# Layer-0 graph projection folds the layer norm into its weights, with reordered start-up loads and score shift

A Trainium2 kernel in Tile, reviewed for correctness before it was run.

## The reference

~~~python
import numpy as np
import jax
import jax.numpy as jnp
def _softmax(x, axis=-1):
    return jax.nn.softmax(x, axis=axis)
def _gelu(x):
    return jax.nn.gelu(x, approximate=True)
def _silu(x):
    return jax.nn.silu(x)
def _sigmoid(x):
    return jax.nn.sigmoid(x)
def _layernorm(x, axis=-1, eps=1e-5):
    m = jnp.mean(x, axis=axis, keepdims=True)
    v = jnp.var(x, axis=axis, keepdims=True)
    return (x - m) / jnp.sqrt(v + eps)
def _scatter_add(tgt, idx, src, axis=0):
    return tgt.at[idx].add(src)
def _segment_sum(src, seg, n):
    return jax.ops.segment_sum(src, seg, n)
kernel_name = 'mk_adj_ffn_d2_adj_256_772a80'
def setup_inputs(seed: int = 0):
    np.random.seed(seed)
    _w = jnp.asarray
    def _rec_inputs():
        import jax
        import jax.numpy as jnp
        _gk = jax.random.key(seed)
        x = -0.0005207 + 1.001 * jax.random.normal(jax.random.fold_in(_gk, 1), (3327, 256), jnp.float32)
        _a = jax.random.bernoulli(jax.random.fold_in(_gk, 2), 0.00480914, (3327, 3327))
        _a = jnp.logical_or(_a, jnp.swapaxes(_a, -1, -2))
        _a = jnp.logical_or(_a, jnp.eye(3327, dtype=bool))
        adj = _a.astype(jnp.int32)
        return x, adj
    x, adj = _rec_inputs()
    def _L0_gnn_setup():
        import jax, jax.numpy as jnp
        import numpy as np
        N, IN_DIM, OUT_DIM, HEADS = (8192, 256, 256, 2)
        C = OUT_DIM // HEADS
        ALPHA = 0.2
        NEG = -9000000000000000.0
        key = jax.random.key(seed)
        ks = jax.random.split(key, 9)
        h = jax.random.normal(ks[0], (N, IN_DIM), dtype=jnp.float32)
        adj = jax.random.randint(ks[1], (N, N), 0, 2, dtype=jnp.int32)
        def xav(k, shape):
            fan_in, fan_out = (shape[1], shape[0])
            s = 1.414 * np.sqrt(6.0 / (fan_in + fan_out))
            return jax.random.uniform(k, shape, jnp.float32, -s, s)
        W1 = xav(ks[2], (HEADS * C, IN_DIM))
        W2 = xav(ks[3], (HEADS * C, IN_DIM))
        W3 = xav(ks[4], (HEADS * C, IN_DIM))
        b1 = jnp.zeros((HEADS * C,), jnp.float32)
        b2 = jnp.zeros((HEADS * C,), jnp.float32)
        b3 = jnp.zeros((HEADS * C,), jnp.float32)
        sa = 1.414 * np.sqrt(6.0 / (HEADS + 2 * C))
        a = jax.random.uniform(ks[5], (HEADS, 2 * C), jnp.float32, -sa, sa)
        return {'h': h, 'adj': adj, 'W1': W1, 'b1': b1, 'W2': W2, 'b2': b2, 'W3': W3, 'b3': b3, 'a': a}
    _L0_gnn_all = _L0_gnn_setup()
    _L0_gnn_in = {k: v for k, v in _L0_gnn_all.items() if k in ('W1', 'b1', 'W2', 'b2', 'W3', 'b3', 'a', )}
    del _L0_gnn_all
    def _L0_ffn_setup():
        import jax, jax.numpy as jnp
        import numpy as np
        D_MODEL = 256
        N_EXPERTS = 16
        HIDDEN = 512
        SCALE = 0.02
        key = jax.random.key(seed)
        ks = jax.random.split(key, 5)
        x = jax.random.normal(ks[0], (4, 8192, D_MODEL), dtype=jnp.float32)
        gate_w = jax.random.normal(ks[1], (D_MODEL, N_EXPERTS), dtype=jnp.float32) * SCALE
        gate_b = jnp.zeros((N_EXPERTS,), dtype=jnp.float32)
        w1 = jax.random.normal(ks[2], (N_EXPERTS, D_MODEL, HIDDEN), dtype=jnp.float32) * SCALE
        w2 = jax.random.normal(ks[3], (N_EXPERTS, D_MODEL, HIDDEN), dtype=jnp.float32) * SCALE
        w3 = jax.random.normal(ks[4], (N_EXPERTS, HIDDEN, D_MODEL), dtype=jnp.float32) * SCALE
        return {'x': x, 'gate_w': gate_w, 'gate_b': gate_b, 'w1': w1, 'w2': w2, 'w3': w3}
    _L0_ffn_all = _L0_ffn_setup()
    _L0_ffn_in = {k: v for k, v in _L0_ffn_all.items() if k in ('gate_w', 'gate_b', 'w1', 'w2', 'w3', )}
    del _L0_ffn_all
    def _L1_gnn_setup():
        import jax, jax.numpy as jnp
        import numpy as np
        N = 8192
        F_IN = 256
        F_OUT = 256
        ALPHA = 0.2
        NEG_BIG = -9000000000000000.0
        key = jax.random.key(seed)
        k1, k2, k3, k4 = jax.random.split(key, 4)
        h = jax.random.normal(k1, (N, F_IN), dtype=jnp.float32)
        adj = jax.random.randint(k2, (N, N), 0, 2, dtype=jnp.int32)
        W = jax.random.normal(k3, (F_IN, F_OUT), dtype=jnp.float32) * (1.414 / np.sqrt(F_IN))
        a = jax.random.normal(k4, (2 * F_OUT, 1), dtype=jnp.float32) * (1.414 / np.sqrt(2 * F_OUT))
        return {'h': h, 'adj': adj, 'W': W, 'a': a}
    _L1_gnn_all = _L1_gnn_setup()
    _L1_gnn_in = {k: v for k, v in _L1_gnn_all.items() if k in ('W', 'a', )}
    del _L1_gnn_all
    def _L1_ffn_setup():
        import jax, jax.numpy as jnp
        import numpy as np
        C = 256
        EPS = 1e-05
        N_ITERS = 30
        def _layernorm(x, w, bias):
            mu = jnp.mean(x, axis=-1, keepdims=True)
            var = jnp.mean(jnp.square(x - mu), axis=-1, keepdims=True)
            return (x - mu) * jax.lax.rsqrt(var + EPS) * w + bias
        key = jax.random.key(seed)
        kx, kw, kb, klw, klb = jax.random.split(key, 5)
        x = jax.random.normal(kx, (8, 2048, C), dtype=jnp.float32)
        bound = 1.0 / np.sqrt(C)
        W = jax.random.uniform(kw, (C, C), minval=-bound, maxval=bound, dtype=jnp.float32)
        b = jax.random.uniform(kb, (C,), minval=-bound, maxval=bound, dtype=jnp.float32)
        ln_w = jnp.ones((C,), dtype=jnp.float32)
        ln_b = jnp.zeros((C,), dtype=jnp.float32)
        return {'x': x, 'ln_w': ln_w, 'ln_b': ln_b, 'W': W, 'b': b}
    _L1_ffn_all = _L1_ffn_setup()
    _L1_ffn_in = {k: v for k, v in _L1_ffn_all.items() if k in ('ln_w', 'ln_b', 'W', 'b', )}
    del _L1_ffn_all
    return {
        "x": x,
        "adj": adj,
        "L0_gnn_W1": _L0_gnn_in["W1"],
        "L0_gnn_b1": _L0_gnn_in["b1"],
        "L0_gnn_W2": _L0_gnn_in["W2"],
        "L0_gnn_b2": _L0_gnn_in["b2"],
        "L0_gnn_W3": _L0_gnn_in["W3"],
        "L0_gnn_b3": _L0_gnn_in["b3"],
        "L0_gnn_a": _L0_gnn_in["a"],
        "L0_ffn_gate_w": _L0_ffn_in["gate_w"],
        "L0_ffn_gate_b": _L0_ffn_in["gate_b"],
        "L0_ffn_w1": _L0_ffn_in["w1"],
        "L0_ffn_w2": _L0_ffn_in["w2"],
        "L0_ffn_w3": _L0_ffn_in["w3"],
        "L1_gnn_W": _L1_gnn_in["W"],
        "L1_gnn_a": _L1_gnn_in["a"],
        "L1_ffn_ln_w": _L1_ffn_in["ln_w"],
        "L1_ffn_ln_b": _L1_ffn_in["ln_b"],
        "L1_ffn_W": _L1_ffn_in["W"],
        "L1_ffn_b": _L1_ffn_in["b"],
    }
def reference(x, adj, L0_gnn_W1, L0_gnn_b1, L0_gnn_W2, L0_gnn_b2, L0_gnn_W3, L0_gnn_b3, L0_gnn_a, L0_ffn_gate_w, L0_ffn_gate_b, L0_ffn_w1, L0_ffn_w2, L0_ffn_w3, L1_gnn_W, L1_gnn_a, L1_ffn_ln_w, L1_ffn_ln_b, L1_ffn_W, L1_ffn_b):
    import jax
    import jax.numpy as jnp
    def _L0_gnn_ref(h, adj, W1, b1, W2, b2, W3, b3, a):
        import jax, jax.numpy as jnp
        import numpy as np
        N, IN_DIM, OUT_DIM, HEADS = (8192, 256, 256, 2)
        C = OUT_DIM // HEADS
        ALPHA = 0.2
        NEG = -9000000000000000.0
        n = h.shape[0]
        W1h = (h @ W1.T + b1).reshape(n, HEADS, C)
        W2h = (h @ W2.T + b2).reshape(n, HEADS, C)
        W3h = (h @ W3.T + b3).reshape(n, HEADS, C)
        a1, a2 = (a[:, :C], a[:, C:])
        s1 = jnp.einsum('nhc,hc->nh', W1h, a1)
        s2 = jnp.einsum('nhc,hc->nh', W2h, a2)
        e = jax.nn.leaky_relu(s1[:, None, :] + s2[None, :, :], ALPHA)
        e = jnp.where(adj[:, :, None] == 1, e, NEG)
        att = jax.nn.softmax(e, axis=1)
        h_prime = jnp.einsum('ijh,jhc->ihc', att, W3h)
        return h_prime.reshape(n, HEADS * C)
    def _L0_ffn_ref(x, gate_w, gate_b, w1, w2, w3):
        import jax, jax.numpy as jnp
        import numpy as np
        D_MODEL = 256
        N_EXPERTS = 16
        HIDDEN = 512
        SCALE = 0.02
        n_experts = w1.shape[0]
        logits = jnp.einsum('bsd,de->bse', x, gate_w) + gate_b
        probs = jax.nn.softmax(logits, axis=-1)
        top_probs, top_idx = jax.lax.top_k(probs, 2)
        top_probs = top_probs / jnp.sum(top_probs, axis=-1, keepdims=True)
        dispatch = jnp.sum(jax.nn.one_hot(top_idx, n_experts, dtype=x.dtype) * top_probs[..., None], axis=-2)
        h1 = jnp.einsum('bsd,edh->bseh', x, w1)
        h2 = jnp.einsum('bsd,edh->bseh', x, w2)
        hidden = jax.nn.silu(h1) * h2
        expert_out = jnp.einsum('bseh,eho->bseo', hidden, w3)
        return jnp.einsum('bseo,bse->bso', expert_out, dispatch)
    def _L1_gnn_ref(h, adj, W, a):
        import jax, jax.numpy as jnp
        import numpy as np
        N = 8192
        F_IN = 256
        F_OUT = 256
        ALPHA = 0.2
        NEG_BIG = -9000000000000000.0
        wh = h @ W
        wh1 = wh @ a[:F_OUT, :]
        wh2 = wh @ a[F_OUT:, :]
        e = wh1 + wh2.T
        e = jnp.where(e > 0, e, ALPHA * e)
        e = jnp.where(adj > 0, e, NEG_BIG)
        attention = jax.nn.softmax(e, axis=-1)
        h_prime = attention @ wh
        return jax.nn.elu(h_prime)
    def _L1_ffn_ref(x, ln_w, ln_b, W, b):
        import jax, jax.numpy as jnp
        import numpy as np
        C = 256
        EPS = 1e-05
        N_ITERS = 30
        def _layernorm(x, w, bias):
            mu = jnp.mean(x, axis=-1, keepdims=True)
            var = jnp.mean(jnp.square(x - mu), axis=-1, keepdims=True)
            return (x - mu) * jax.lax.rsqrt(var + EPS) * w + bias
        def step(h, _):
            h = h + 0.01 * jnp.tanh(h)
            h = h * jax.nn.sigmoid(h)
            h = _layernorm(h, ln_w, ln_b)
            h = jnp.einsum('bsc,dc->bsd', h, W) + b
            return (h, None)
        x, _ = jax.lax.scan(step, x, None, length=N_ITERS)
        return x
    x = x + _L0_gnn_ref(_layernorm(x, axis=-1), adj, L0_gnn_W1, L0_gnn_b1, L0_gnn_W2, L0_gnn_b2, L0_gnn_W3, L0_gnn_b3, L0_gnn_a)
    x = x + _L0_ffn_ref((_layernorm(x, axis=-1))[None], L0_ffn_gate_w, L0_ffn_gate_b, L0_ffn_w1, L0_ffn_w2, L0_ffn_w3)[0]
    x = x + _L1_gnn_ref(_layernorm(x, axis=-1), adj, L1_gnn_W, L1_gnn_a)
    x = x + _L1_ffn_ref((_layernorm(x, axis=-1))[None], L1_ffn_ln_w, L1_ffn_ln_b, L1_ffn_W, L1_ffn_b)[0]
    return x
~~~

## The kernel before

This version passed the check below.

Parts that the change does not touch are left out, as marked.

~~~python
from collections import deque
from contextlib import ExitStack
from functools import partial
from itertools import cycle
import concourse.bass as bass
import concourse.tile as tile
from concourse import mybir
from concourse.masks import make_identity
from concourse._compat import with_exitstack
F32 = mybir.dt.float32
I32 = mybir.dt.int32
BF16 = mybir.dt.bfloat16
FP8 = mybir.dt.float8e4
AF = mybir.ActivationFunctionType
ALU = mybir.AluOpType
AX = mybir.AxisListType
PSUM = bass.MemoryType.PSUM
P = 128
ALPHA = 0.2
EPS = 1e-5
N_STEPS = 30
S = 100.0
G = 4
MOST = 6
@with_exitstack
def gat_moe_gat_recurrent_ffn(ctx: ExitStack, tc: tile.TileContext, a: dict, out: bass.AP):
    nc = tc.nc
    N, D = a["x"].shape
    KD = D // P
    NT = (N + P - 1) // P
    NP = NT * P
    PAIRS = NT // 2
    REST = N - 2 * P * (PAIRS - 1)
    assert NT % 2 == 0 and N == NP - 1
    E = a["gate_w"].shape[1]
    HID = a["w1"].shape[2]
    FH = HID // P
    assert D == 2 * P and KD == 2
    groups = [range(t, min(t + G, NT)) for t in range(0, NT, G)]
    groups0 = [range(0, 4), range(4, 10), range(10, 16), range(16, 22), range(22, 26)]
    groups1 = [range(max(t - 2, 0), t + 2) for t in range(0, NT, G)]
    groups2 = [range(t, min(t + 3, NT)) for t in range(0, NT, 3)]
    assert groups0[-1][-1] == NT - 1
    def rows(t):
        return P if t < NT - 2 else (REST + 1 - t % 2) // 2
    def spread(n):
        cut = n - n % 16
        return [r for r in ((0, cut), (cut, n)) if r[0] < r[1]]
    def every_partition(ap, n):
        return bass.AP(tensor=ap.tensor, offset=ap.offset, ap=[[0, P], [1, n]])
    const = ctx.enter_context(tc.tile_pool(name="const", bufs=1))
    small = ctx.enter_context(tc.tile_pool(name="small", bufs=4))
    state = ctx.enter_context(tc.tile_pool(name="state", bufs=1))
    x = state.tile([P, NT, D], F32, name="x")
    nc.vector.memset(x[:, NT - 1, :], 0.0)
    if REST < P:
        nc.vector.memset(x[:, NT - 2, :], 0.0)
    def move_pairs(dram, tile, c0, c1, into_dram):
        def move(dst, src):
            nc.sync.dma_start(*((dst, src) if into_dram else (src, dst)))
        full = min(c1, PAIRS - 1)
        if full > c0:
# ... lines 63 to 66 left out
        if c1 == PAIRS:
            base, last = (PAIRS - 1) * 2 * P, 2 * (PAIRS - 1 - c0)
            for r0, r1 in spread(REST // 2):
                move(
                    dram[base + 2 * r0 : base + 2 * r1, :].rearrange("(p b) d -> p (b d)", b=2),
                    tile[r0:r1, last : last + 2, :].rearrange("p b d -> p (b d)"),
                )
            if REST % 2:
                move(dram[base + REST - 1 : base + REST, :], tile[REST // 2 : REST // 2 + 1, last, :])
    for ts in groups:
        move_pairs(a["x"], x[:, ts[0] : ts[-1] + 1, :], ts[0] // 2, (ts[-1] + 1) // 2, False)
    ident = const.tile([P, P], F32, name="ident")
    make_identity(nc, ident)
    neg_half = const.tile([P, MOST], F32, name="neg_half")
    nc.vector.memset(neg_half, -0.5)
    real = const.tile([P, 1], F32, name="real")
    nc.gpsimd.iota(
        real, pattern=[[0, 1]], base=rows(NT - 1), channel_multiplier=-1, allow_small_or_imprecise_dtypes=True
    )
    nc.vector.tensor_scalar(real, real, 0.0, None, op0=ALU.is_gt)
    def inverse(src, scale=1.0):
        n = len(src)
        mv = small.tile([P, MOST, 2], F32, name="mv")
        for j in range(n):
            st = small.tile([P, 6], F32, name="st")
            nc.vector.bn_stats(st, src[j])
            nc.vector.bn_aggr(mv[:, j, :], st)
        ve = small.tile([P, MOST], F32, name="ve")
        nc.vector.tensor_scalar(ve[:, :n], mv[:, :n, 1], EPS, 1.0 / scale**2, op0=ALU.add, op1=ALU.mult)
        r = small.tile([P, MOST], F32, name="rstd")
        power = nc.gpsimd.tensor_tensor(r[:, :n], ve[:, :n], neg_half[:, :n], ALU.pow)
        return r, mv, power.ins
    def normalized(src, dst, scale=1.0):
        r, mv, power = inverse(src, scale)
        for j in range(len(src)):
            nc.vector.tensor_scalar(
                dst[j], src[j], mv[:, j, 0:1], r[:, j : j + 1], op0=ALU.subtract, op1=ALU.mult
            )
        return power
    def without_mean(wv, n_out, ones, p):
        for k in range(KD):
            nc.tensor.matmul(p[:, :n_out], lhsT=ones, rhs=wv[:, k, :], start=(k == 0), stop=(k == KD - 1))
        for k in range(KD):
            nc.vector.scalar_tensor_tensor(
                wv[:, k, :], p[:, :n_out], -1.0 / D, wv[:, k, :], op0=ALU.mult, op1=ALU.add
            )
    def turned(two, work, ps):
        pt = ps.tile([P, 2, KD, P], F32, name="bank")
        hT = work.tile([P, 2, KD, P], F32, name="hT")
        for j in range(2):
            for k in range(KD):
                nc.tensor.transpose(pt[:, j, k, :], two[:, j, k * P : (k + 1) * P], ident)
        nc.scalar.copy(hT, pt)
        return hT
    def project(groups, wv, n_out, finish, work, ps, ps_p, aside, raw=True):
        pending = None
        def products(hT, t, r):
            for j in range(2):
                p = ps_p()
                for k in range(KD):
                    nc.tensor.matmul(
                        p[:, :n_out], lhsT=hT[:, j, k, :], rhs=wv[:, k, :], start=(k == 0), stop=(k == KD - 1)
                    )
                finish(t + j, p, *([r[:, j : j + 1]] if raw else []))
        for ts in groups:
            n = len(ts)
            tiles = [x[:, t, :] for t in ts]
            if raw:
                r, _, power = inverse(tiles)
            else:
                xn = work.tile([P, G, D], F32, name="xn")
                power = normalized(tiles, [xn[:, j, :] for j in range(n)])
            aside(ts, power)
            for j0 in range(0, n, 2):
                hT = turned(x[:, ts[j0] : ts[j0] + 2, :] if raw else xn[:, j0 : j0 + 2, :], work, ps)
                if pending:
                    products(*pending)
                pending = hT, ts[j0], r[:, j0 : j0 + 2] if raw else None
        products(*pending)
    class Scores:
        def __init__(self, pool, heads, s=None):
            self.s = pool.tile([P, NT, 2, heads], F32, name="s") if s is None else s
            self.row = pool.tile([P, NT, heads], F32, name="row")
            self.full = pool.tile([P, NT, heads], F32, name="full")
            self.part = pool.tile([P, NT, heads], F32, name="part")
            self.minus = pool.tile([P, NT, heads], F32, name="minus")
        def finish(self, t0, t1):
            nc.scalar.activation(self.full[:, t0:t1], self.s[:, t0:t1, 1], AF.Exp)
            nc.scalar.activation(self.part[:, t0:t1], self.s[:, t0:t1, 1], AF.Exp, scale=ALPHA)
            nc.scalar.activation(self.row[:, t0:t1], self.s[:, t0:t1, 0], AF.Exp, scale=1.0 - ALPHA)
            nc.vector.tensor_scalar(self.minus[:, t0:t1], self.part[:, t0:t1], -1.0, None, op0=ALU.mult)
    quick = []
    def attend(sc, wh, heads, row_groups, per_bank, finish, finished, pools, later, leave=False):
        work, rows_p, ps_r, ps_o = pools
        W = wh.shape[3]
        most = max(len(ts) for ts in row_groups)
        parts = [(ts, h) for ts in row_groups for h in range(heads)]
        def row_factors(ts, h):
            rb = rows_p.tile([P, most * P], F32, name="rb")
            for c0 in range(0, len(ts), 4):
                some = ts[c0 : c0 + 4]
                p = ps_r.tile([P, 4, P], F32, name="bank")
                for c, t in enumerate(some):
                    nc.tensor.matmul(
                        p[:, c, :], lhsT=sc.row[:, t, h : h + 1].to_broadcast([P, P]), rhs=ident,
                        start=True, stop=True,
                    )
                nc.scalar.copy(
                    rb[:, c0 * P : (c0 + len(some)) * P], p[:, : len(some), :].rearrange("p c q -> p (c q)")
                )
            return rb
        def close(ts, h, po):
            for c, t in enumerate(ts):
                pr = rows(t)
                r = small.tile([P, 1], F32, name="r")
                nc.vector.reciprocal(r[:pr], po[c][:pr, W - 1 : W])
                finish(t, pr, h, po[c][:pr, : W - 1], r[:pr])
                yield
            if h == heads - 1:
                yield from finished(ts)
        closing = iter(())
        following = row_factors(*parts[0])
        for k, (ts, h) in enumerate(parts):
            n = len(ts)
            rb = following
            acc = [ps_o.tile([P, 512], F32, name=f"acc{q}") for q in range((n + per_bank - 1) // per_bank)]
            po = [acc[c // per_bank][:, (c % per_bank) * W : (c % per_bank + 1) * W] for c in range(n)]
            for j in range(NT):
                if j == NT // 2 and k + 1 < len(parts):
                    following = row_factors(*parts[k + 1])
                e = work.tile([P, most * P], F32, name="e")
                nc.scalar.activation(
                    e[:, : n * P], rb[:, : n * P], AF.Relu,
                    scale=sc.full[:, j, h : h + 1], bias=sc.minus[:, j, h : h + 1],
                )
                pT = work.tile([P, most * P], F32, name="pT")
                masked = nc.vector.scalar_tensor_tensor(
                    pT[:, : n * P], e[:, : n * P], sc.part[:, j, h : h + 1],
                    adjT[:, j // 2, ts[0] * P : (ts[-1] + 1) * P, j % 2], op0=ALU.add, op1=ALU.mult,
                )
                for c in range(n):
                    nc.tensor.matmul(
                        po[c], lhsT=pT[:, c * P : (c + 1) * P], rhs=wh[:, j, h, :],
                        start=(j == 0 and c % per_bank == 0), stop=(j == NT - 1),
                        skip_group_check=True,
                    )
                if j >= 2 and (next(closing, later) is later and later and later[0] in quick or later and j % 2 == 0):
                    later.popleft()(masked.ins)
            for _ in closing:
                pass
            while later and later[0] in quick:
                later.popleft()(None)
            closing = close(ts, h, po)
        if leave:
            return closing
        for _ in closing:
            pass
        while later:
            later.popleft()(None)
    graph = ctx.enter_context(tc.tile_pool(name="graph", bufs=1))
    adj_pairs = graph.tile([P, PAIRS, NP], BF16, name="adjT")
    adjT = adj_pairs.bitcast(FP8).rearrange("p c (i b) -> p c i b", b=2)
    def take_graph(ts, behind):
        b = in_bytes
        first, n = ts[0] * P, len(ts) * P
        pieces = [(0, n, N + 1)]
        if first + n == NP:
            pieces = [(0, n - 2, N + 1), (n - 2, n - 1, N)]
            nc.sync.dma_start(b[n - 2 : n, :], no_row.bitcast(FP8))
        for r0, r1, w in pieces:
            with tc.issue_after(behind):
                behind = nc.gpsimd.dma_start(
                    b[r0:r1, :w],
                    bass.AP(
                        tensor=a["adj"].tensor, offset=a["adj"].offset + (first + r0) * N, ap=[[N, r1 - r0], [1, w]]
                    ),
                ).ins
        pairs = b.bitcast(BF16)[:n].rearrange("(c p i) n -> c i p n", p=P, i=2)
        for c in range(len(ts) // 2):
            for i in range(2):
                t = ts[0] + 2 * c + i
                nc.sync.dma_start(adj_pairs[:, :, t * P : (t + 1) * P], pairs[c, i], transpose=True)
        return behind
    CAP = NT * P
    SLOTS = (2 * N - E) // P + E
    ALWAYS = (2 * N + E * P // 2) // P + 2
    dram = ctx.enter_context(tc.tile_pool(name="dram", bufs=1, space=bass.MemoryType.DRAM))
    lists = dram.tile([E * CAP, 2], F32, name="lists")
    table_x = dram.tile([NP, D], F32, name="table_x")
    given = dram.tile([2 * NP + SLOTS * P, D], F32, name="given")
    in_bytes = dram.tile([MOST * P, NP], FP8, name="in_bytes")
    no_row = dram.tile([2, NP // 4], F32, name="no_row")
    rec = ctx.enter_context(tc.tile_pool(name="rec", bufs=1))
    lw = rec.tile([P, KD], F32, name="lw")
    lb = rec.tile([P, KD], F32, name="lb")
    fb = rec.tile([P, D], F32, name="fb")
    ones_r = rec.tile([P, P], F32, name="ones_r")
    def layer1_parameters():
        for dst, src in (
            (wv1[:, :, 2:], a["gW"].rearrange("(k p) c -> p k c", p=P)),
            (va.rearrange("p s d -> p (s d)"), every_partition(a["ga"], 2 * D)),
            (fW, a["fWT"].rearrange("(k p) d -> p k d", p=P)),
            (lw, a["ln_w"]),
            (lb, a["ln_b"]),
            (fb, every_partition(a["fb"], D)),
        ):
            tc.keep_in_program_order(nc.scalar.dma_start(dst, src))
        nc.vector.memset(ones_r, 1.0)
    def score_vectors():
        for k in range(KD):
            for s in range(2):
                tc.keep_in_program_order(
                    nc.vector.scalar_tensor_tensor(
                        prod, wv1[:, k, 2:], 1.0, va[:, s, :], op0=ALU.mult, op1=ALU.mult,
# ... lines 281 to 283 left out
    with ExitStack() as moe:
        route_p = moe.enter_context(tc.tile_pool(name="route", bufs=1))
        ones = route_p.tile([P, P], F32, name="ones")
        nc.vector.memset(ones, 1.0)
        before = route_p.tile([P, P], F32, name="before")
        part = route_p.tile([P, 1], F32, name="part")
        rank = route_p.tile([P, 1, E], F32, name="rank")
        region = route_p.tile([P, 1, E], F32, name="region")
        pair = route_p.tile([P, NT, 2, 2], F32, name="pair")
        seen = route_p.tile([P, NT + 1, E], F32, name="seen")
        nc.vector.memset(seen[:, 0, :], 0.0)
        gw = route_p.tile([P, KD, E], F32, name="gate_w")
        gb = route_p.tile([P, 1, E], F32, name="gate_b")
        H = 2
        C = D // H
        keep = moe.enter_context(tc.tile_pool(name="keep0", bufs=1))
        wh = keep.tile([P, NT, H, C + 1], F32, name="wh")
        sc = Scores(keep, H)
        ps = moe.enter_context(tc.tile_pool(name="ps0", bufs=4, space=PSUM))
        ps_o = moe.enter_context(tc.tile_pool(name="ps0o", bufs=2, space=PSUM))
        nc.vector.memset(wh[:, :, :, C : C + 1], 1.0)
        def bank():
            return ps.tile([P, 512], F32, name="bank")
        with ExitStack() as pre:
            work = pre.enter_context(tc.tile_pool(name="work0", bufs=2))
            hold = pre.enter_context(tc.tile_pool(name="hold0", bufs=1))
            zero = hold.tile([P, E * CAP * 2 // P], F32, name="zero")
            nc.vector.memset(zero, 0.0)
            nc.scalar.dma_start(lists.rearrange("(p n) k -> p (n k)", p=P), zero)
            for k in range(2):
                nc.scalar.dma_start(given[k * NP + N : (k + 1) * NP, :], zero[: NP - N, :D])
            nc.scalar.dma_start(no_row, zero[:2, : NP // 4])
            def once(name, shape, src):
                t = hold.tile(shape, F32, name=name)
                nc.gpsimd.dma_start(t, src)
                return t
            w1 = once("gw1", [P, H, D], a["W1"].rearrange("(h c) d -> c h d", c=P))
            w2 = once("gw2", [P, H, D], a["W2"].rearrange("(h c) d -> c h d", c=P))
            aT = once("gaT", [P, 2, H], a["aT"].rearrange("(s c) h -> c s h", c=P))
            b1 = once("gb1", [P, H], a["b1"])
            b2 = once("gb2", [P, H], a["b2"])
            b3 = once("gb3", [P, D], every_partition(a["b3"], D))
            wv = hold.tile([P, KD, D + 2 * H], F32, name="wv")
            nc.gpsimd.dma_start(wv[:, :, :D], a["W3T"].rearrange("(k p) c -> p k c", p=P))
            pv = bank()
            for q, (s, h, k) in enumerate((s, h, k) for s in range(2) for h in range(H) for k in range(KD)):
                nc.tensor.matmul(
                    pv[:, q : q + 1], lhsT=(w1, w2)[s][:, h, k * P : (k + 1) * P], rhs=aT[:, s, h : h + 1],
                    start=True, stop=True,
                )
            nc.vector.tensor_copy(
                wv[:, :, D:].rearrange("p k q -> p q k"), pv[:, : 2 * H * KD].rearrange("p (q k) -> p q k", k=KD)
            )
            shift = hold.tile([P, 2, H], F32, name="shift")
            nc.vector.memset(shift, 0.0)
            pv = bank()
            for h in range(H):
                for s, b in ((0, b1), (1, b2)):
                    nc.tensor.matmul(
                        pv[:, h : h + 1], lhsT=b[:, h : h + 1].to_broadcast([P, P]), rhs=aT[:, s, h : h + 1],
                        start=(s == 0), stop=(s == 1),
                    )
            nc.vector.tensor_copy(shift[:, 0, :], pv[:, :H])
            def split0(t, p):
                nc.vector.tensor_tensor(
                    wh[:, t, :, :C], p[:, :D].rearrange("p (h c) -> p h c", h=H),
                    b3.rearrange("p (h c) -> p h c", h=H), ALU.add,
                )
                nc.vector.tensor_tensor(
                    sc.s[:, t], p[:, D : D + 2 * H].rearrange("p (s h) -> p s h", h=H), shift, ALU.add
                )
                if t % G == G - 1 or t == NT - 1:
                    sc.finish(t - t % G, t + 1)
            behind = None
            def first_rows(ts, power):
                nonlocal behind
                behind = power
                if ts is groups[3]:
                    take_graph(groups0[0], behind)
            project(groups, wv, D + 2 * H, split0, work, ps, bank, first_rows, False)
            nc.vector.tensor_scalar(wh[:, NT - 1], wh[:, NT - 1], real[:, 0:1], None, op0=ALU.mult)
            for ts in groups0[1:3]:
                behind = take_graph(ts, behind)
            nc.gpsimd.dma_start(gw, a["gate_w"].rearrange("(k p) e -> p k e", p=P))
            nc.gpsimd.dma_start(gb[:, 0, :], every_partition(a["gate_b"], E))
            def numbers(dst, pattern, base, step):
                nc.gpsimd.iota(
                    dst, pattern=pattern, base=base, channel_multiplier=step, allow_small_or_imprecise_dtypes=True
                )
            numbers(part, [[0, 1]], 0, 1)
            numbers(rank[:, 0, :], [[-1, E]], E, 0)
            numbers(region[:, 0, :], [[CAP, E]], 0, 0)
            for k in range(2):
                numbers(pair[:, :, k, 0], [[P, NT]], k * NP, 1)
            nc.gpsimd.affine_select(
                out=before, in_=ones, pattern=[[1, P]], compare_op=ALU.is_gt, fill=0.0, base=0, channel_multiplier=-1
            )
        def add_scaled(t, pr, h, po, r):
            xs = x[:pr, t, h * C : (h + 1) * C]
            nc.vector.scalar_tensor_tensor(xs, po, r, xs, op0=ALU.mult, op1=ALU.add)
        run = moe.enter_context(tc.tile_pool(name="edge0", bufs=3))
        rows_p = moe.enter_context(tc.tile_pool(name="rows0", bufs=2))
        gate = moe.enter_context(tc.tile_pool(name="gate", bufs=1))
        turn = moe.enter_context(tc.tile_pool(name="turn", bufs=2))
        def route(ts):
            n, t0 = len(ts), ts[0]
            whole = [P, n, E]
            normalized([x[:, t, :] for t in ts], [row[:, j, :] for j in range(n)])
            here = slice(t0 * P, (t0 + n) * P)
            nc.scalar.dma_start(table_x[here, :].rearrange("(t p) d -> p t d", p=P), row[:, :n, :])
            yield
            pg = bank()[:, : n * E].rearrange("p (j e) -> p j e", e=E)
            for j0 in range(0, n, 2):
                hT = turned(row[:, j0 : j0 + 2, :], turn, ps)
                for j in range(2):
                    for k in range(KD):
                        nc.tensor.matmul(
                            pg[:, j0 + j, :], lhsT=hT[:, j, k, :], rhs=gw[:, k, :], start=(k == 0), stop=(k == KD - 1)
                        )
                yield
            def wide(col):
                return col[:, :n, None].to_broadcast(whole)
            def gtile(name):
                return gate.tile([P, MOST, E], F32, name=name)[:, :n, :]
            def gcol(name):
                return gate.tile([P, MOST], F32, name=name)
            logit, one, two, tmp = gtile("logit"), gtile("one"), gtile("two"), gtile("tmp")
            nc.vector.tensor_tensor(logit, pg, gb.to_broadcast(whole), ALU.add)
            def best(hot, m, r):
                nc.vector.tensor_reduce(m[:, :n], logit, AX.X, ALU.max)
                nc.vector.tensor_tensor(hot, logit, wide(m), ALU.is_equal)
                nc.vector.tensor_tensor(hot, hot, rank.to_broadcast(whole), ALU.mult)
                nc.vector.tensor_reduce(r[:, :n], hot, AX.X, ALU.max)
                nc.vector.tensor_tensor(hot, hot, wide(r), ALU.is_equal)
# ... lines 418 to 423 left out
            nc.vector.tensor_tensor(tmp, one, two, ALU.add)
            last = rows(ts[-1])
            if last < P:
                nc.gpsimd.affine_select(
                    out=tmp[:, n - 1, :], in_=tmp[:, n - 1, :], pattern=[[0, E]], compare_op=ALU.is_gt,
                    fill=0.0, base=last, channel_multiplier=-1,
                )
            for j, t in enumerate(ts):
                nc.vector.tensor_tensor(seen[:, t + 1, :], seen[:, t, :], tmp[:, j, :], ALU.add)
            yield
            pp = bank()[:, : n * E].rearrange("p (j e) -> p j e", e=E)
            nc.tensor.matmul(pp, lhsT=before, rhs=tmp, start=True, stop=False)
            nc.tensor.matmul(pp, lhsT=ones, rhs=seen[:, t0 : t0 + n, :], start=False, stop=True)
            place = gtile("place")
            nc.vector.tensor_tensor(place, pp, region.to_broadcast(whole), ALU.add)
            at = gate.tile([P, 2, MOST], F32, name="at")
            ati = gate.tile([P, 2, MOST], I32, name="ati")
# ... lines 441 to 446 left out
            nc.vector.tensor_tensor(d[:, :n], m2[:, :n], m1[:, :n], ALU.subtract)
            nc.scalar.activation(d[:, :n], d[:, :n], AF.Exp)
            nc.vector.tensor_scalar(both[:, :n], d[:, :n], 1.0, None, op0=ALU.add)
            nc.vector.reciprocal(pair[:, t0 : t0 + n, 0, 1], both[:, :n])
            nc.vector.tensor_tensor(
                pair[:, t0 : t0 + n, 1, 1], d[:, :n], pair[:, t0 : t0 + n, 0, 1], ALU.mult
            )
            yield
            def list_tokens(j, t, s, behind):
                put = nc.gpsimd.indirect_dma_start(
                    out=lists, out_offset=bass.IndirectOffsetOnAxis(ap=ati[: rows(t), s, j : j + 1], axis=0),
                    in_=pair[: rows(t), t, s, :], in_offset=None,
                )
                tc.declare_no_dep(put.ins, group="places", reason="no two tokens have the same place in the lists")
                tc.add_to_no_dep_group("places", put.ins)
                if behind:
                    tc.add_manual_dep(
                        put.ins, behind.name,
                        mybir.DependencyInfo(mybir.DependencyClass.Sync, mybir.DependencyReason.DATA),
                        reason="spread over the columns",
                    )
                if (t, s) == (ts[-1], 1) and groups0.index(ts) < 2:
                    take_graph(groups0[groups0.index(ts) + 3], put.ins)
            for j, t in enumerate(ts):
                for s in range(2):
                    later.append(partial(list_tokens, j, t, s))
            if ts is groups0[2]:
                pieces = begin_tiles()
                def piece(behind):
                    if next(pieces, pieces) is not pieces:
                        later.appendleft(piece)
                quick.append(piece)
                later.append(piece)
        FIRST = 16
        EARLY = groups0[2][-1] + 1
        assert EARLY < NT - 1 and (2 * P * EARLY - E * (P - 1)) / P >= FIRST
        SETS = 3
        BLOCKS = 4
        BLOCK = E * NT // BLOCKS
        assert BLOCK * BLOCKS == E * NT and BLOCK <= P
        hold = moe.enter_context(tc.tile_pool(name="hold1", bufs=1))
        table = hold.tile([1, 2, SLOTS], I32, name="table")
        used = hold.tile([1, 1], I32, name="used")
        which = hold.tile([P, SLOTS], I32, name="which")
        to = hold.tile([P, SLOTS], I32, name="to")
        weight = hold.tile([P, SLOTS], F32, name="weight")
        taken = hold.tile([E, 1], F32, name="taken")
        first_set = hold.tile([P, 3 * KD * HID], F32, name="first_set")
        row = gate.tile([P, MOST, D], F32, name="row")
        listed = row.rearrange("p j d -> p (j d)")[:BLOCK, : BLOCKS * P * 2]
        listed = listed.rearrange("c (b p k) -> c b p k", b=BLOCKS, k=2)
        begin = hold.tile([P, BLOCKS], F32, name="begin")
        numbers(begin, [[BLOCK * P, BLOCKS]], 0, P)
        two = rec.tile([P, 2, SLOTS], F32, name="prod")
        numbers(two[:, 0, :], [[1, SLOTS]], 0, 0)
        numbers(two[:, 1, :], [[P, SLOTS]], 2 * NP, 1)
        cnt = hold.tile([E, 6], F32, name="cnt")
        cnti = hold.tile([E, 1], I32, name="cnti")
        vec = hold.tile([E, 3], F32, name="vec")
        nc.vector.tensor_copy(vec[:, 0:1], part[:E])
        room_m = rec.tile([P, 2, SLOTS], F32, name="bb")
        room_r = rec.tile([P, 3, SLOTS], F32, name="fW")
        room_p = rec.tile([P, BLOCKS, SLOTS], F32, name="va")
        room_t = rec.tile([P, 2, SLOTS], F32, name="wc")
        def find_tiles(end, s0, n):
            here = slice(s0, s0 + n)
            nc.sync.dma_start(
                listed.rearrange("c b p k -> c b (p k)"), lists.rearrange("(b c p) k -> c b (p k)", c=BLOCK, p=P)
            )
            pc = bank()
            nc.tensor.matmul(pc[:E, 0:1], lhsT=seen[:, end, :], rhs=ones[:, 0:1], start=True, stop=True)
            nc.vector.tensor_copy(cnt[:, 0:1], pc[:E, 0:1])
            nc.vector.tensor_scalar(cnt[:, 1:2], pc[:E, 0:1], float(P - 1 if s0 else 0), None, op0=ALU.add)
            nc.vector.tensor_copy(cnti, cnt[:, 1:2])
            nc.vector.tensor_scalar(cnti, cnti, 7, None, op0=ALU.arith_shift_right)
# ... lines 522 to 524 left out
            yield
            nc.tensor.matmul(pc[:E, 1:2], lhsT=before[:E, :E], rhs=cnt[:, 2:3], start=True, stop=True)
            if s0:
                nc.tensor.matmul(pc[0:1, 2:3], lhsT=cnt[:, 2:3], rhs=ones[:E, 0:1], start=True, stop=True)
                nc.vector.tensor_copy(used, pc[0:1, 2:3])
            nc.vector.tensor_copy(cnt[:, 3:4], pc[:E, 1:2])
            if not s0:
                nc.vector.tensor_scalar(cnt[:, 4:5], cnt[:, 3:4], -1.0, float(n), op0=ALU.mult, op1=ALU.add)
                nc.vector.tensor_scalar(cnt[:, 4:5], cnt[:, 4:5], 0.0, None, op0=ALU.max)
# ... lines 534 to 552 left out
            yield
            pq = bank()[:, : 3 * n].rearrange("p (q s) -> p q s", q=3)
            for q in range(3):
                nc.tensor.matmul(
                    pq[:, q, :], lhsT=vec[:, q : q + 1].to_broadcast([E, P]), rhs=mine[:, 1, :], start=True, stop=True
                )
            nc.vector.tensor_copy(table[:, 0, here], pq[0:1, 0, :])
            if not s0:
                nc.vector.memset(table[:, 1, :SETS], 1)
            s1 = max(s0, SETS)
# ... lines 563 to 580 left out
            yield
            pw = bank()[:, : 2 * n].rearrange("p (k s) -> p k s", k=2)
            for k in range(2):
                for b in range(BLOCKS):
# ... lines 585 to 595 left out
        def gathered(s):
            if s % 3 == 0 or s == ALWAYS:
                places.append(rows_p.tile([P, MOST * P], F32, name="rb"))
# ... lines 599 to 606 left out
        def matrices(s):
            if s == 1:
                sets.append(keep.tile([P, NT * H * (C + 1)], F32, name="wh"))
# ... lines 610 to 635 left out
        def features_first(row):
            pt = ps_o.tile([P, 512], F32, name="acc0")[:, :D].rearrange("p (k q) -> p k q", k=KD)
            hT = turn.tile([P, 2, KD, P], F32, name="hT")[:, 0]
# ... lines 639 to 641 left out
            return hT
        def product(hT, w):
            p = bank().rearrange("p (f q) -> p f q", f=FH)
            for f in range(FH):
# ... lines 646 to 651 left out
        def edge(name):
            return run.tile([P, MOST * P], F32, name=name)[:, :HID].rearrange("p (f q) -> p f q", f=FH)
        ahead = deque()
        def work_off(s0, s1, aside):
            hT = features_first(ahead.popleft())
            made = None
            for s in range(s0, s1 + 1):
# ... lines 659 to 679 left out
                if s > s0:
                    w3 = ew[(s - 1) % SETS][2]
                    po = ps_o.tile([P, 512], F32, name="acc1")[:, :D]
# ... lines 683 to 706 left out
        weights(1)
        def aside():
            for _ in closing:
                if later:
# ... lines 711 to 717 left out
        prod = rec.tile([P, D], F32, name="prod")
        fW = rec.tile([P, KD, D], F32, name="fW")
        wc = rec.tile([P, KD, D], F32, name="wc")
        bb = rec.tile([P, D], F32, name="bb")
        wv1 = rec.tile([P, KD, D + 2], F32, name="wv1")
        va = rec.tile([P, 2, D], F32, name="va")
# ... lines 724 to 734 left out
    kept = dram.tile([NP, D], F32, name="kept")
    steps = ctx.enter_context(tc.tile_pool(name="steps", bufs=2))
    with ExitStack() as st:
        keep = st.enter_context(tc.tile_pool(name="keep2", bufs=1))
        s_wh = keep.tile([P, NT, 1, D + 3], F32, name="s_wh")
# ... lines 740 to 742 left out
        work = st.enter_context(tc.tile_pool(name="work2", bufs=2))
        ps = st.enter_context(tc.tile_pool(name="ps2", bufs=2, space=PSUM))
        ps_o = st.enter_context(tc.tile_pool(name="ps2o", bufs=2, space=PSUM))
        names = cycle(("th", "z", "zT"))
        def add_results(some):
            for ts in some:
                n, two = len(ts), []
                for k in range(2):
                    here = slice(k * NP + ts[0] * P, k * NP + (ts[-1] + 1) * P)
                    two.append(steps.tile([P, G, D], F32, name=next(names))[:, :n, :])
# ... lines 753 to 758 left out
        def spot():
            nonlocal count
            count += 1
            return ps_o.tile([P, 512], F32, name=f"acc{count % 3}")
# ... lines 763 to 772 left out
        run = st.enter_context(tc.tile_pool(name="edge2", bufs=3))
        rows_p = st.enter_context(tc.tile_pool(name="rows2", bufs=2))
        fin = st.enter_context(tc.tile_pool(name="fin2", bufs=2))
        def add_elu(t, pr, h, po, r):
            low = fin.tile([P, D], F32, name="low")
            high = fin.tile([P, D], F32, name="high")
# ... lines 779 to 790 left out
        pb = ps.tile([P, 512], F32, name="bank")[:, :D]
# ... lines 792 to 797 left out
        pc = ps.tile([P, 512], F32, name="bank")[:, :D]
# ... lines 799 to 804 left out
    with ExitStack() as st:
        ps_t = st.enter_context(tc.tile_pool(name="ps3t", bufs=2, space=PSUM))
        ps_o = st.enter_context(tc.tile_pool(name="ps3o", bufs=2, space=PSUM))
        last_p = st.enter_context(tc.tile_pool(name="last", bufs=2))
        def inv_norm(stats, n):
            v = small.tile([P, G, 2], F32, name="v")
            for j in range(n):
                nc.vector.bn_aggr(v[:, j, :], stats[:, j, :])
            r = small.tile([P, G], F32, name="rr")
# ... lines 814 to 816 left out
        def turn_group(ts):
            n = len(ts)
            hs = x[:, ts[0] : ts[0] + n, :]
            th = steps.tile([P, G, D], F32, name="th")
            z = steps.tile([P, G, D], F32, name="z")
# ... lines 822 to 824 left out
            stats = small.tile([P, G, 6], F32, name="stats")
            pt = ps_t.tile([P, G, KD, P], F32, name="pt")
# ... lines 827 to 833 left out
        def next_state(step, ts, pt, stats, pieces):
# ... lines 835 to 837 left out
            zT = steps.tile([P, G, KD, P], F32, name="zT")
# ... lines 839 to 841 left out
            po = ps_o.tile([P, G, D], F32, name="po")
# ... lines 843 to 854 left out
            if step == N_STEPS - 1:
                here = slice(ts[0] * P, (ts[-1] + 1) * P)
                old = last_p.tile([P, G, D], F32, name="old")
# ... lines 858 to 865 left out
_OUT = ((3327, 256), "float32")
def kernel(**inputs):
# ... lines 868 to 898 left out
    for name, v in laid_out.items():
        v = _np.ascontiguousarray(v)
        arrays[f"in_{name}_dram"] = v
        args[name] = nc.dram_tensor(f"in_{name}_dram", v.shape, _mybir.dt.from_np(v.dtype), kind="ExternalInput").ap()
    out = nc.dram_tensor("out_0_dram", _OUT[0], _mybir.dt.from_np(_np.dtype(_OUT[1])), kind="ExternalOutput").ap()
# ... lines 904 to 908 left out
~~~

## The change

The first graph layer now projects the raw rows of `x`. Its weights have their column mean removed, and each product is scaled by the row's inverse deviation, as the second graph layer already does, so no normalized copy of `x` is needed. Weight preparation moves into a `prepare` callback that runs after the first transposes. The loads are spread over the sync, scalar and gpsimd queues, and the first adjacency block is fetched two groups earlier. The attention bias becomes the `bias` of the row-factor exponential.

~~~diff
--- before.py
+++ after.py
@@ -72,10 +72,12 @@
                     tile[r0:r1, last : last + 2, :].rearrange("p b d -> p (b d)"),
                 )
             if REST % 2:
                 move(dram[base + REST - 1 : base + REST, :], tile[REST // 2 : REST // 2 + 1, last, :])
-    for ts in groups:
-        move_pairs(a["x"], x[:, ts[0] : ts[-1] + 1, :], ts[0] // 2, (ts[-1] + 1) // 2, False)
+    def load_rows(some):
+        for ts in some:
+            move_pairs(a["x"], x[:, ts[0] : ts[-1] + 1, :], ts[0] // 2, (ts[-1] + 1) // 2, False)
+    load_rows(groups[:1])
     ident = const.tile([P, P], F32, name="ident")
     make_identity(nc, ident)
     neg_half = const.tile([P, MOST], F32, name="neg_half")
     nc.vector.memset(neg_half, -0.5)
@@ -106,55 +108,61 @@
     def without_mean(wv, n_out, ones, p):
         for k in range(KD):
             nc.tensor.matmul(p[:, :n_out], lhsT=ones, rhs=wv[:, k, :], start=(k == 0), stop=(k == KD - 1))
         for k in range(KD):
-            nc.vector.scalar_tensor_tensor(
+            last = nc.vector.scalar_tensor_tensor(
                 wv[:, k, :], p[:, :n_out], -1.0 / D, wv[:, k, :], op0=ALU.mult, op1=ALU.add
             )
+        return last.ins
     def turned(two, work, ps):
         pt = ps.tile([P, 2, KD, P], F32, name="bank")
         hT = work.tile([P, 2, KD, P], F32, name="hT")
         for j in range(2):
             for k in range(KD):
                 nc.tensor.transpose(pt[:, j, k, :], two[:, j, k * P : (k + 1) * P], ident)
         nc.scalar.copy(hT, pt)
         return hT
-    def project(groups, wv, n_out, finish, work, ps, ps_p, aside, raw=True):
-        pending = None
+    def project(groups, wv, n_out, finish, work, ps, ps_p, aside, prepare=None):
+        pending = made = None
         def products(hT, t, r):
             for j in range(2):
                 p = ps_p()
                 for k in range(KD):
                     nc.tensor.matmul(
                         p[:, :n_out], lhsT=hT[:, j, k, :], rhs=wv[:, k, :], start=(k == 0), stop=(k == KD - 1)
                     )
-                finish(t + j, p, *([r[:, j : j + 1]] if raw else []))
+                finish(t + j, p, r[:, j : j + 1])
         for ts in groups:
-            n = len(ts)
-            tiles = [x[:, t, :] for t in ts]
-            if raw:
-                r, _, power = inverse(tiles)
-            else:
-                xn = work.tile([P, G, D], F32, name="xn")
-                power = normalized(tiles, [xn[:, j, :] for j in range(n)])
+            with tc.issue_after(made) if made and ts not in groups[:2] else ExitStack():
+                r, _, power = inverse([x[:, t, :] for t in ts])
             aside(ts, power)
-            for j0 in range(0, n, 2):
-                hT = turned(x[:, ts[j0] : ts[j0] + 2, :] if raw else xn[:, j0 : j0 + 2, :], work, ps)
+            for j0 in range(0, len(ts), 2):
+                hT = turned(x[:, ts[j0] : ts[j0] + 2, :], work, ps)
+                if prepare and pending and not made:
+                    made = prepare()
                 if pending:
                     products(*pending)
-                pending = hT, ts[j0], r[:, j0 : j0 + 2] if raw else None
+                pending = hT, ts[j0], r[:, j0 : j0 + 2]
         products(*pending)
     class Scores:
-        def __init__(self, pool, heads, s=None):
+        def __init__(self, pool, heads, s=None, shift=None):
+            self.shift = shift
             self.s = pool.tile([P, NT, 2, heads], F32, name="s") if s is None else s
             self.row = pool.tile([P, NT, heads], F32, name="row")
             self.full = pool.tile([P, NT, heads], F32, name="full")
             self.part = pool.tile([P, NT, heads], F32, name="part")
             self.minus = pool.tile([P, NT, heads], F32, name="minus")
         def finish(self, t0, t1):
             nc.scalar.activation(self.full[:, t0:t1], self.s[:, t0:t1, 1], AF.Exp)
             nc.scalar.activation(self.part[:, t0:t1], self.s[:, t0:t1, 1], AF.Exp, scale=ALPHA)
-            nc.scalar.activation(self.row[:, t0:t1], self.s[:, t0:t1, 0], AF.Exp, scale=1.0 - ALPHA)
+            if self.shift is None:
+                nc.scalar.activation(self.row[:, t0:t1], self.s[:, t0:t1, 0], AF.Exp, scale=1.0 - ALPHA)
+            else:
+                for h in range(self.row.shape[2]):
+                    nc.scalar.activation(
+                        self.row[:, t0:t1, h], self.s[:, t0:t1, 0, h], AF.Exp,
+                        scale=1.0 - ALPHA, bias=self.shift[:, h : h + 1],
+                    )
             nc.vector.tensor_scalar(self.minus[:, t0:t1], self.part[:, t0:t1], -1.0, None, op0=ALU.mult)
     quick = []
     def attend(sc, wh, heads, row_groups, per_bank, finish, finished, pools, later, leave=False):
         work, rows_p, ps_r, ps_o = pools
@@ -297,71 +305,75 @@
         H = 2
         C = D // H
         keep = moe.enter_context(tc.tile_pool(name="keep0", bufs=1))
         wh = keep.tile([P, NT, H, C + 1], F32, name="wh")
-        sc = Scores(keep, H)
+        shift = keep.tile([P, H], F32, name="shift")
+        sc = Scores(keep, H, shift=shift)
         ps = moe.enter_context(tc.tile_pool(name="ps0", bufs=4, space=PSUM))
         ps_o = moe.enter_context(tc.tile_pool(name="ps0o", bufs=2, space=PSUM))
         nc.vector.memset(wh[:, :, :, C : C + 1], 1.0)
         def bank():
             return ps.tile([P, 512], F32, name="bank")
         with ExitStack() as pre:
             work = pre.enter_context(tc.tile_pool(name="work0", bufs=2))
             hold = pre.enter_context(tc.tile_pool(name="hold0", bufs=1))
+            def once(engine, name, shape, src):
+                t = hold.tile(shape, F32, name=name)
+                tc.keep_in_program_order(engine.dma_start(t, src))
+                return t
+            wv = hold.tile([P, KD, D + 2 * H], F32, name="wv")
+            nc.sync.dma_start(wv[:, :, :D], a["W3T"].rearrange("(k p) c -> p k c", p=P))
+            load_rows(groups[1:])
+            aT = once(nc.scalar, "gaT", [P, 2, H], a["aT"].rearrange("(s c) h -> c s h", c=P))
+            w1 = once(nc.scalar, "gw1", [P, H, D], a["W1"].rearrange("(h c) d -> c h d", c=P))
+            w2 = once(nc.scalar, "gw2", [P, H, D], a["W2"].rearrange("(h c) d -> c h d", c=P))
+            b1 = once(nc.gpsimd, "gb1", [P, H], a["b1"])
+            b2 = once(nc.gpsimd, "gb2", [P, H], a["b2"])
+            b3 = once(nc.gpsimd, "gb3", [P, D], every_partition(a["b3"], D))
             zero = hold.tile([P, E * CAP * 2 // P], F32, name="zero")
-            nc.vector.memset(zero, 0.0)
-            nc.scalar.dma_start(lists.rearrange("(p n) k -> p (n k)", p=P), zero)
-            for k in range(2):
-                nc.scalar.dma_start(given[k * NP + N : (k + 1) * NP, :], zero[: NP - N, :D])
-            nc.scalar.dma_start(no_row, zero[:2, : NP // 4])
-            def once(name, shape, src):
-                t = hold.tile(shape, F32, name=name)
-                nc.gpsimd.dma_start(t, src)
-                return t
-            w1 = once("gw1", [P, H, D], a["W1"].rearrange("(h c) d -> c h d", c=P))
-            w2 = once("gw2", [P, H, D], a["W2"].rearrange("(h c) d -> c h d", c=P))
-            aT = once("gaT", [P, 2, H], a["aT"].rearrange("(s c) h -> c s h", c=P))
-            b1 = once("gb1", [P, H], a["b1"])
-            b2 = once("gb2", [P, H], a["b2"])
-            b3 = once("gb3", [P, D], every_partition(a["b3"], D))
-            wv = hold.tile([P, KD, D + 2 * H], F32, name="wv")
-            nc.gpsimd.dma_start(wv[:, :, :D], a["W3T"].rearrange("(k p) c -> p k c", p=P))
-            pv = bank()
-            for q, (s, h, k) in enumerate((s, h, k) for s in range(2) for h in range(H) for k in range(KD)):
-                nc.tensor.matmul(
-                    pv[:, q : q + 1], lhsT=(w1, w2)[s][:, h, k * P : (k + 1) * P], rhs=aT[:, s, h : h + 1],
-                    start=True, stop=True,
-                )
-            nc.vector.tensor_copy(
-                wv[:, :, D:].rearrange("p k q -> p q k"), pv[:, : 2 * H * KD].rearrange("p (q k) -> p q k", k=KD)
-            )
-            shift = hold.tile([P, 2, H], F32, name="shift")
-            nc.vector.memset(shift, 0.0)
-            pv = bank()
-            for h in range(H):
-                for s, b in ((0, b1), (1, b2)):
+            zeros = [(lists.rearrange("(p n) k -> p (n k)", p=P), zero)]
+            zeros += [(given[k * NP + N : (k + 1) * NP, :], zero[: NP - N, :D]) for k in range(2)]
+            zeros += [(no_row, zero[:2, : NP // 4])]
+            def prepare():
+                pv = bank()
+                for q, (s, h, k) in enumerate((s, h, k) for s in range(2) for h in range(H) for k in range(KD)):
                     nc.tensor.matmul(
-                        pv[:, h : h + 1], lhsT=b[:, h : h + 1].to_broadcast([P, P]), rhs=aT[:, s, h : h + 1],
-                        start=(s == 0), stop=(s == 1),
-                    )
-            nc.vector.tensor_copy(shift[:, 0, :], pv[:, :H])
-            def split0(t, p):
-                nc.vector.tensor_tensor(
-                    wh[:, t, :, :C], p[:, :D].rearrange("p (h c) -> p h c", h=H),
-                    b3.rearrange("p (h c) -> p h c", h=H), ALU.add,
-                )
-                nc.vector.tensor_tensor(
-                    sc.s[:, t], p[:, D : D + 2 * H].rearrange("p (s h) -> p s h", h=H), shift, ALU.add
+                        pv[:, q : q + 1], lhsT=(w1, w2)[s][:, h, k * P : (k + 1) * P], rhs=aT[:, s, h : h + 1],
+                        start=True, stop=True,
+                    )
+                nc.vector.tensor_copy(
+                    wv[:, :, D:].rearrange("p k q -> p q k"), pv[:, : 2 * H * KD].rearrange("p (q k) -> p q k", k=KD)
+                )
+                last = without_mean(wv, D + 2 * H, ones, bank())
+                pv = bank()
+                for h in range(H):
+                    for s, b in ((0, b1), (1, b2)):
+                        nc.tensor.matmul(
+                            pv[:, h : h + 1], lhsT=b[:, h : h + 1].to_broadcast([P, P]), rhs=aT[:, s, h : h + 1],
+                            start=(s == 0), stop=(s == 1),
+                        )
+                nc.vector.tensor_scalar(shift, pv[:, :H], 1.0 - ALPHA, None, op0=ALU.mult)
+                nc.vector.memset(zero, 0.0)
+                for dst, src in zeros:
+                    tc.keep_in_program_order(nc.scalar.dma_start(dst, src))
+                return last
+            def split0(t, p, r):
+                nc.vector.scalar_tensor_tensor(
+                    wh[:, t, :, :C], p[:, :D].rearrange("p (h c) -> p h c", h=H), r,
+                    b3.rearrange("p (h c) -> p h c", h=H), op0=ALU.mult, op1=ALU.add,
+                )
+                nc.vector.tensor_scalar(
+                    sc.s[:, t], p[:, D : D + 2 * H].rearrange("p (s h) -> p s h", h=H), r, None, op0=ALU.mult
                 )
                 if t % G == G - 1 or t == NT - 1:
                     sc.finish(t - t % G, t + 1)
             behind = None
             def first_rows(ts, power):
                 nonlocal behind
                 behind = power
-                if ts is groups[3]:
+                if ts is groups[1]:
                     take_graph(groups0[0], behind)
-            project(groups, wv, D + 2 * H, split0, work, ps, bank, first_rows, False)
+            project(groups, wv, D + 2 * H, split0, work, ps, bank, first_rows, prepare)
             nc.vector.tensor_scalar(wh[:, NT - 1], wh[:, NT - 1], real[:, 0:1], None, op0=ALU.mult)
             for ts in groups0[1:3]:
                 behind = take_graph(ts, behind)
             nc.gpsimd.dma_start(gw, a["gate_w"].rearrange("(k p) e -> p k e", p=P))
~~~

## The check

The check is the build for the chip, then a run in the instruction-level simulator with its race detector on. The run must end, and the outputs must be finite and agree with the reference within bounds. The ways it can end:

A. it passes
B. a data race: two accesses to the same memory (SBUF, PSUM or DRAM) that nothing orders, a PSUM bank conflict among them
C. a semaphore race: a wait that different increments can meet, or an increment or clear that is not ordered with a wait and can change what the wait sees
D. deadlock or hang: instructions wait on each other for ever, whether the build finds the cycle, the simulator stops, or the run times out
E. NaN or inf turns up in an output or on the way
F. wrong values: finite, but they differ from the reference by more than the check allows
G. a read of memory that was never written or still holds another tile's data, or an access out of bounds
H. the build refuses the kernel: no space, an operand or instruction that the hardware rules do not allow, or a check of the builder such as low-precision accumulation
I. the chip stops the program with an error

## The review, before the run

**Algebra.** For a row with mean m and inverse deviation r, `(x-m)*r @ W` equals `r * (x @ (W - colmean(W)))`. `without_mean` multiplies by an all-ones `lhsT`, so every partition holds the column sum. It then adds `-1/D` times that sum to `wv[:, k, :]`. It covers `D + 2*H` = 260 columns, so the four score columns are corrected too, and 260 fp32 fit one bank. `split0` multiplies by `r` before it adds `b3`, which is the right order.

**Shift.** The old code added the shift only to `s[:, t, 0]`, and only `row` reads that half. The new bias is `pv * (1.0 - ALPHA)`, applied after `scale=1.0 - ALPHA`, so the exponent is 0.8*(s+shift). The ScalarE page of the Trainium skill gives func(scale*in+bias), which agrees. `full` and `part` never used the shift. The `row` and `s` slices are both [P, n].

**Order in `project`.** In group 0, `j0=0` leaves `pending` set. At `j0=2`, `prepare()` is traced before the first `products`. All writes of `wv` and `shift` therefore precede the matmuls and `sc.finish` that read them. The in-place update of `wv` waits for both sum matmuls through `p`. `ones` is set to 1.0 earlier, in `route`.

**Cycles.** `made` is the last VectorE update of `wv`. It needs the W3T, w1, w2 and aT loads, `ones`, and two banks. The `issue_after(made)` edges bind only the VectorE work of group 2 onward, all traced later. Nothing `made` needs comes from those groups. The `keep_in_program_order` loads and zero stores also point forward, and the zero stores need only `memset(zero)`.

**Slots.**
- PSUM tag `bank` has four slots. Two transposes and the first two `prepare` banks fill them. The third `prepare` bank takes the first transpose's slot after `nc.scalar.copy(hT, pt)`, and the products follow.
- Total PSUM is 4 + 2*2 = 8 banks, as before.
- `hT` has two buffers. The third is written after `products` on the first is traced.
- `rstd` has four buffers. A group's `r` lives only until the next group's first `products`.

**DRAM and loads.**
- `load_rows(groups[1:])` is traced before `project`, so every `bn_stats` follows its load. The pad memsets stay ahead of the loads.
- The zero stores to `lists`, `given` and `no_row` come later than before, but still ahead of every scatter and of the last `take_graph`.
- The earlier `take_graph` for `groups0[0]` covers rows 0 to 511 at width N+1 = NP, so the transposes read only written bytes. It does not use `no_row`.
- The loads moved to HWDGE are fp32 to fp32 with no cast.

**Padding row.** Row 127 of tile 25 is zero, so r is about 316 and the products are 0. `wh` there becomes `b3` and is then cleared by `real`. Scores are 0 and everything stays finite.

**Operands.** `scalar_tensor_tensor` in `split0` has one PSUM tensor, one SBUF tensor and a [P,1] scalar, all starting at partition 0. The VectorE limit of one PSUM tensor input, stated on the PSUM page of the skill, is kept.

**Numerics.** Everything stays fp32. Row means of `x` are small against its deviation, so removing the mean through the weights loses little. Near ties in the top-2 routing may round differently, but the earlier version carried comparable noise.

**Least trust.** SBUF space deserves the least trust. `shift` moves from `hold0` to `keep0`, which stays open through the expert phase, and costs about 32 bytes per partition there. The visible tiles of that phase sum to roughly 209.7 kB against about 212,800 bytes usable (about 208 KiB per the SBUF page). About 3 kB is left for the omitted lines, so 32 bytes is unlikely to tip it. `work0` itself shrinks by 8 kB without `xn`. The second `project` call is also out of view. It must rely on the old default `raw=True`, and under the new default `prepare=None` it behaves as before.

Chances: A 0.88, B 0.02, C 0.01, D 0.03, E 0.01, F 0.02, G 0.01, H 0.02, I 0.00.

Forecast: A

## The result

The version passed the check. It also gave the right result on a Trainium2 chip.

## Which parts matter

Each of these was run through the same check:

- the change without its part at lines 110 to 113 (from `nc.vector.scalar_tensor_tensor(`) of the kernel before: passed the check

## Why

The change holds because each moved piece of work is still traced before its consumer and the new scaling is algebraically the old normalization. The build, the simulator check and a Trainium2 run all accept it.

**Weights before products.** In group 0 the first pair only sets `pending`. On the second pair `made = prepare()` is traced before `products(*pending)`, so the first matmul of `products` comes after the copy into `wv[:, :, D:]` and after the mean removal. Tile derives the waits from that order. Had `prepare()` been called after `products`, the first products would have read score columns never written and weights still carrying their mean (not run).

**Mean and scale.** `without_mean(wv, D + 2 * H, ones, bank())` follows the copy of the score columns and covers all 260. If only the first `D` columns were centred, the scores would keep a term `r * m * colsum` (not run). In `split0`, `op0=ALU.mult, op1=ALU.add` applies `r` before `b3`. Adding `b3` before the scaling would scale the bias as well (not run).

**Shift.** `row` is exp(0.8 * s + `shift`). `shift` is stored with `1.0 - ALPHA` already multiplied in, which matches the old exp(0.8 * (s + shift)). Without that factor the biased exponent would be wrong wherever the shift is not zero. The set-up makes `b1` and `b2` zero, so the check could not have seen it.

**The part left out.** The part at lines 110 to 113 adds `last =` and `return last.ins`. By the code, without them `without_mean` returns None, so `prepare` returns None and `made` stays false. Two things follow.
- `tc.issue_after(made)` is never entered.
- `if prepare and pending and not made` is true on every pair but the first. With 26 tiles there are 13 pairs, so `prepare` is traced 12 times.

That version passed. The `issue_after` edges are therefore not needed for the result. The repeated preparation is harmless because the score columns are rewritten raw and centred again, centring already centred columns subtracts about zero, and the zero stores all still precede the scatters. Nothing shown measures its speed.

**Banks.** Tag `bank` has four slots. Two transposes and the first two `prepare` banks fill them. The third `prepare` bank can take the slot that the first `nc.scalar.copy(hT, pt)` releases, and that copy depends on nothing in `prepare`. Since the build finds slot deadlocks, its success closes this.

**Zero stores.** They now follow the loads on the scalar queue. They are traced in group 0, ahead of the scatters into `lists` and of the only `take_graph` call that reads `no_row`, which is the one for the last group. The earlier call, at `groups[1]`, covers rows 0 to 511 and does not touch it.

**Not settled.** No run isolates the shift, the earlier `take_graph` or the queue changes. The agreement shown is for inputs from the set-up code, with zero layer-0 biases.

## On a chip

The result reports a right answer on a Trainium2 chip, so little is left open beyond the simulator for this input. Nothing shown covers repeated runs, other inputs or speed, and with `b1`, `b2` and `b3` zero in the set-up code neither run tests the bias paths with nonzero values.

## The review in hindsight

The forecast was right. The deciding step was tracing `project` by hand: "At `j0=2`, `prepare()` is traced before the first `products`", together with the check that all 260 columns are centred and that `r` is applied before `b3`. The slot count for `bank` was carried far enough to show that the third `prepare` bank can take the slot freed by the copy out of the first transpose.

There are two gaps. The review treated `made` as an ordering edge and looked for cycles, but did not say that `made` is also the run-once guard for `prepare`. The line `if prepare and pending and not made` shows it, and the run without the returned instruction turns on it. The review also checked the shift algebra correctly without saying that the set-up makes `b1` and `b2` zero, so this part rests on reading alone.

The least trust went to SBUF space. The build settled that: the moved `shift` tile fits.

## What to carry to other kernels

When a normalization is folded into weights, check that every projected column is centred, that the row scale comes before any bias, and that the weight update is traced before the first product. When a returned instruction both orders work and guards a run-once step, work out what happens if it is None; here a repeated preparation was harmless because centring already centred columns changes next to nothing and the score columns are rewritten raw before each centring. Look at which inputs the set-up makes zero, since a passing check cannot show that those terms are scaled or added correctly.
